# A change to a kernel

A Trainium2 kernel in raw Bass. Each change is traced through the code before it is run; then its result is given, and at the end why.

## The inputs

From the reference program:

~~~python
kernel_name = 'mk_lm_tower_d1_tok_ids768_r4_c03f96'
~~~

The reference program's inputs, by name, type and shape:

~~~text
x: int32 [8, 256]
mask_BS_f1_0: float32 [8, 256]
L0_tok_W3: float32 [64, 5, 3]
L0_tok_W5: float32 [64, 5, 5]
L0_tok_W7: float32 [64, 5, 7]
L0_tok_ln_gamma: float32 [192]
L0_tok_ln_beta: float32 [192]
L0_attn_Wq: float32 [192, 256]
L0_attn_Wk: float32 [192, 256]
L0_attn_Wv: float32 [192, 256]
L0_attn_Wo: float32 [256, 192]
L0_attn_Wg: float32 [192, 192]
L0_ffn_router_w: float32 [192, 8]
L0_ffn_w_gate: float32 [8, 192, 192]
L0_ffn_w_up: float32 [8, 192, 192]
L0_ffn_w_down: float32 [8, 192, 192]
L0_ffn_ws_gate: float32 [192, 768]
L0_ffn_ws_up: float32 [192, 768]
L0_ffn_ws_down: float32 [768, 192]
L0_ffn_sg_w: float32 [192, 1]
L0_ffn_sg_b: float32 [1]
~~~

## The kernel

This version passes the check below. Parts that the changes do not touch are left out, as marked.

~~~python
from contextlib import ExitStack
import concourse.bass as bass
import numpy as np
from concourse import mybir
F32 = mybir.dt.float32
F32R = mybir.dt.float32r
I32 = mybir.dt.int32
U32 = mybir.dt.uint32
ALU = mybir.AluOpType
AX = mybir.AxisListType
ACT = mybir.ActivationFunctionType
AX = mybir.AxisListType
P = 128
B, S, D = 8, 256, 192
TILES = B * S // P
GROUPS = 4
GT = TILES // GROUPS
GN = GT * P
D1 = D - P
HEADS, HD = 4, 64
TAPS, CLS = 7, 5
WIN = TAPS * CLS
EXPERTS, HID = 8, 192
# ... lines 24 to 26 left out
SHARED = 768
HTILES = SHARED // P
CHUNK = 2 * HID
CHUNKS = EXPERTS + 2 * SHARED // CHUNK
ROUTER = 32
WIN_LO = 64
UROWS = WIN_LO + WIN
def pieces(xt, blocks, cols, tok):
    for a, b in ((0, 0), (0, 1), (1, 0), (2, 2), (2, 3)):
        yield xt[:, a, tok], blocks[:, b, cols]
def tower(nc, windows, classes, conv_w, tok_mask, gamma, beta, w_qk, w_vg, w_o, ident_in, w_gu, w_dn, w_sdn,
          w_router, gate_bias, counting, out):
    ctx = ExitStack()
    with ctx:
        def sb(name, shape, dt=F32):
            return ctx.enter_context(nc.sbuf_tensor(name, shape, dt))
# ... lines 43 to 46 left out
        bank = [ctx.enter_context(nc.psum_tensor(f"bank{i}", [P, 512], F32)) for i in range(8)]
        h = sb("h", [P, TILES, D])
        ident = sb("ident", [P, P])
# ... lines 50 to 54 left out
        mean3 = sb("mean3", [P, TILES])
        rstd3 = sb("rstd3", [P, TILES])
        half_neg = sb("half_neg", [P, GT])
        zero = sb("zero", [P, D])
        wgu = sb("wgu", [P, 4, CHUNKS * CHUNK], F32R)
        stage = sb("stage", [P, LANES, 2, CHUNK])
        count = sb("count", [P, P + TILES + EXPERTS + SLOTS])
        below, steps = count[:, 0:P], count[:, P:P + TILES]
        desc, slot_no = count[:, P + TILES:P + TILES + EXPERTS], count[:, P + TILES + EXPERTS:]
        ones = sb("ones", [P, P])
        raw_r = sb("raw_r", [P, 2, ROUTER])
# ... lines 66 to 88 stand in the diff
        kphi = sa("kphi", [P, 2, GN])
        qz = sa("qz", [P, HEADS, GN])
        xp1 = sa("xp1", [P, 2, GN])
# ... lines 92 to 97 stand in the diff
        rec = sa("rec", [P, GT, HEADS, 1])
        recB = sa("recB", [P, GT, HEADS, HD])
        oT = sa("oT", [P, 2, GN])
# ... lines 101 to 110 stand in the diff
        gates = sb("gates", [P, 2, TILES])
        tmp = sb("tmp", [P, TILES, EXPERTS])
        tmp2 = sb("tmp2", [P, TILES, EXPERTS])
        one = sb("one", [P, TILES, 1])
        alpha = sb("alpha", [P, 2, TILES])
        taken = sb("taken", [P, TILES, EXPERTS])
        run = sb("run", [P, 2, EXPERTS + TILES, EXPERTS])
        wide = sb("wide", [P, EXPERTS, TILES])
        ends = sb("ends", [P, 3, 4 + EXPERTS])
        at_slot = sb("at_slot", [1, SLOTS, EXPERTS])
        expert_f = sb("expert_f", [1, SLOTS, 1])
# ... lines 122 to 129 stand in the diff
        hs = sb("hs", [P, LANES, HID])
        hsT = sb("hsT", [P, 2, LANES * P])
        ys = sb("ys", [P, LANES, D])
        back = [x3, wgu[:, 0, 0:TILES * D].bitcast(F32).rearrange("p (t d) -> p t d", d=D)]
# ... lines 134 to 142 left out
        s_mean = sem("s_mean")
# ... lines 144 to 152 left out
        s_rs = [sem(f"s_rs{k}") for k in range(3)]
# ... lines 154 to 166 left out
        s_pv = sem("s_pv")
        s_nd = sem("s_nd")
# ... lines 169 to 175 left out
        s_wog = sem("s_wog")
        s_res = sem("s_res")
# ... lines 178 to 182 left out
        s_wr = sem("s_wr")
        s_wdn = sem("s_wdn")
        s_x3 = sem("s_x3")
        s_T3 = sem("s_T3")
        s_hi3 = sem("s_hi3")
        s_lo3 = sem("s_lo3")
        s_lgT = sem("s_lgT")
        s_lgc = sem("s_lgc")
        s_lg = sem("s_lg")
        s_lgv = sem("s_lgv")
        s_r = sem("s_r")
        s_diff = sem("s_diff")
        s_exp = sem("s_exp")
        s_taken = sem("s_taken")
        s_cnt = sem("s_cnt")
# ... lines 198 to 200 left out
        s_sgu = sem("s_sgu")
        s_sg = sem("s_sg")
        s_hid = sem("s_hid")
        s_sdn = sem("s_sdn")
        s_shr = sem("s_shr")
# ... lines 206 to 220 left out
        def wait(eng, s, value):
            if not isinstance(value, int) or value > 0:
                eng.wait_ge(s, value)
# ... lines 224 to 234 left out
        def _(sp):
            sp.dma_start(cls[:, :], classes).then_inc(s_small, 16)
            sp.dma_start(ids[:, 0, :], windows[:, 0:GN]).then_inc(s_win0, 16)
            sp.dma_start(raw_qk, w_qk).then_inc(s_aw, 16)
            sp.dma_start(raw_vg, w_vg).then_inc(s_aw, 16)
            sp.dma_start(wo[:, :, :], w_o).then_inc(s_idn, 16)
            sp.dma_start(ids[:, 1, :], windows[:, GN:2 * GN]).then_inc(s_win, 16)
            sp.dma_start(count[:, :], counting).then_inc(s_cst, 16)
            sp.dma_start(raw_r[:, :, :], w_router).then_inc(s_cst, 16)
            sp.dma_start(gb[:, :], gate_bias).then_inc(s_cst, 16)
            sp.wait_ge(s_const, 1)
            sp.dma_start(sorted_x.rearrange("(s p) d -> p s d", p=P),
                         zero[:, :].unsqueeze(1).to_broadcast([P, SLOTS, D])).then_inc(s_zx, 16)
            sp.wait_ge(s_wlo, 2)
            for g in range(GROUPS):
                if g in (1, 2):
                    sp.wait_ge(s_oh, g)
                    sp.wait_ge(s_win, 16 * g)
                    sp.dma_start(ids[:, (g + 1) % 2, :], windows[:, (g + 1) * GN:(g + 2) * GN]).then_inc(s_win, 16)
                for j in range(LANES):
# ... lines 255 to 261 stand in the diff
                for j in range(LANES):
                    sp.dma_start(xs[:, odd, j, :], sorted_x[bass.ds((i * LANES + j) * P, P), :]
                                 ).then_inc(s_xl[odd * LANES + j], 16)
            def store(i):
                for j in range(LANES):
                    sp.wait_ge(s_ys, LANES * i + j + 1)
                    sp.dma_start(sorted_y[bass.ds((i * LANES + j) * P, P), :], ys[:, j, :]).then_inc(s_st[j], 16)
            sp.wait_ge(s_scat, 16 * 2 * TILES)
            load(0, 0)
            load(1, 1)
            sp.wait_ge(s_xT, 1)
            load(2, 0)
            with sp.Fori(0, (ROUNDS - 3) // 2) as n:
                for k in range(2):
                    sp.wait_ge(s_xT, 2 * n + k + 2)
# ... lines 277 to 280 left out
            for t in range(TILES):
                sp.wait_ge(s_sum, 2 * t + 2)
                sp.wait_ge(s_shr, t + 1)
                sp.dma_start(out[:, t * D:(t + 1) * D], h[:, t, :]).then_inc(s_out, 16)
            sp.wait_ge(s_out, 16 * TILES)
        @block.gpsimd
        def _(pool):
# ... lines 288 to 290 left out
            def rsqrt(k, g):
                pool.wait_ge(s_ve[k], g + 1)
                out = rstd[:, k, :] if k < 2 else rstd3[:, bass.ds(g * GT, GT)]
                var = var_eps[:, k, :] if k < 2 else var_eps3[:, bass.ds(g * GT, GT)]
                pool.tensor_tensor(out, var, half_neg[:, :], ALU.pow).then_inc(s_rs[k], 1)
# ... lines 296 to 300 left out
            def low_chunk(g, j):
                pool.wait_ge(s_ghi, LANES * g + j + 1)
                at = bass.ds((LANES * g + j) * CHUNK, CHUNK)
                pool.tensor_tensor(wgu[:, 1::2, at], stage[:, j, :, :], wgu[:, 0::2, at].bitcast(F32),
                                   ALU.subtract).then_inc(s_glo, 1)
            def attention(g, before, more):
                if before:
                    for j in range(LANES):
                        low_chunk(g - 1, j)
                if more:
                    rsqrt(0, g + 1)
                for n in range(8):
# ... lines 313 to 319 stand in the diff
            pool.memset(vp[:, :, :, :], 1.0).then_inc(s_const, 1)
            pool.memset(ones[:, :], 1.0).then_inc(s_const, 1)
            pool.wait_ge(s_whi, 2)
            pool.tensor_tensor(wvg[:, 1::2, :], raw_vg, wvg[:, 0::2, :].bitcast(F32), ALU.subtract).then_inc(s_wlo, 1)
            rsqrt(1, 0)
            attention(0, False, True)
# ... lines 326 to 334 stand in the diff
                for k in range(2):
                    pool.indirect_dma_start(out=sorted_x, out_offset=bass.IndirectOffsetOnAxis(
                        ap=pos[:, k, t:t + 1].bitcast(U32), axis=0), in_=x3[:, t, :], in_offset=None,
                        bounds_check=SLOTS * P - 1, oob_is_err=True).then_inc(s_scat, 16)
            for j in range(LANES):
                pool.wait_ge(s_st[j], 16 * ROUNDS)
            for t in range(TILES):
                for k in range(2):
                    pool.indirect_dma_start(out=back[k][:, t, :], out_offset=None, in_=sorted_y,
                                            in_offset=bass.IndirectOffsetOnAxis(
# ... lines 345 to 347 left out
        def _(act):
            act.dma_start(cw[:, :], conv_w).then_inc(s_small, 16)
            act.dma_start(msk[:, :], tok_mask).then_inc(s_msk, 16)
            act.dma_start(gam[:, :], gamma).then_inc(s_gb, 16)
            act.dma_start(bet[:, :], beta).then_inc(s_gb, 16)
            act.dma_start(ident[:, :], ident_in).then_inc(s_idn, 16)
            def embed(g):
                for t in range(GT):
                    if t % 2 == 0:
                        act.wait_ge(s_conv, 2 * g + t // 2 + 1)
                    act.activation(emb[:, t, :], bank[t // 2][:, (t % 2) * D:(t % 2 + 1) * D], ACT.Copy,
                                   scale=msk[:, bass.ds(g * GT + t, 1)]).then_inc(s_emb, 1)
            def high(g):
                act.wait_ge(s_T, g + 1)
                act.activation(xt[:, 0, :], bank[0][:, :], ACT.Copy).then_inc(s_hi, 1)
                act.activation(xt[0:D1, 2, :], bank[1][0:D1, :], ACT.Copy).then_inc(s_hi, 1)
            def feature_parts(g):
                for m in range(4):
                    act.wait_ge(s_proj, 8 * g + m + 1)
                    wait(act, s_phi, 6 * g + (-2, 0, 1, 3)[m])
                    act.activation(xp1[:, m % 2, :], bank[2 + m % 2][:, :], ACT.Copy, bias=1.0).then_inc(s_act, 1)
                    act.activation(ex[:, m % 2, :], bank[2 + m % 2][:, :], ACT.Exp).then_inc(s_act, 1)
            def values_gates(g):
                for t in range(GT):
                    act.wait_ge(s_proj, 8 * g + 5 + t)
                    b = bank[2 + t % 2]
                    v = vp[:, t, :, :].rearrange("p (a b) c -> p a (b c)", b=2)
                    for odd in range(2):
                        act.activation(v[:, :, 3 * HD * odd:3 * HD * odd + HD],
# ... lines 377 to 382 stand in the diff
                    if n >= 4:
                        act.wait_ge(s_pv, 8 * g + n - 3)
                    act.activation(sT[:, n % 4, :], bank[4 + n % 2][:, 0:384], ACT.Copy).then_inc(s_ev, 1)
                    if n >= 3 and n % 2:
                        numerators(g, n // 2 - 1)
                    if n == 6 and more:
# ... lines 389 to 395 stand in the diff
            def high_chunk(g, j):
                act.wait_ge(s_wst[j], 16 * g + 16)
                act.activation(wgu[:, 0::2, bass.ds((LANES * g + j) * CHUNK, CHUNK)], stage[:, j, :, :],
                               ACT.Copy).then_inc(s_ghi, 1)
            def attention(g, more):
                feature_parts(g)
                if more:
                    embed(g + 1)
                values_gates(g)
                heads(g, more)
            act.wait_ge(s_const, 1)
            act.activation(rstd3[:, 0:1], zero[:, 0:1], ACT.Exp)
# ... lines 408 to 410 left out
            act.activation(wqk[:, 0::2, :], raw_qk[:, :, :], ACT.Copy).then_inc(s_whi, 1)
            act.activation(wvg[:, 0::2, :], raw_vg[:, :, :], ACT.Copy).then_inc(s_whi, 1)
            high(0)
            act.wait_ge(s_const, 5)
# ... lines 415 to 449 stand in the diff
                act.wait_ge(s_xT, i + 1)
                act.activation(xst[:, 0, :], bank[0][:, 0:LANES * P], ACT.Copy).then_inc(s_xhi, 1)
                act.activation(xst[0:D1, 2, :], bank[1][0:D1, 0:LANES * P], ACT.Copy).then_inc(s_xhi, 1)
            def gate(i, j):
                act.wait_ge(s_gu, LANES * i + j + 1)
                act.activation(sgs[:, j, :], bank[2 + j][:, 0:HID], ACT.Silu).then_inc(s_si, 1)
            def results(i):
                for j in range(LANES):
# ... lines 458 to 460 left out
                    act.activation(ys[:, j, :], down_bank(j), ACT.Copy).then_inc(s_ys, 1)
            def round_(i, before, more):
# ... lines 463 to 470 left out
                act.activation(hsT[:, 0, :], bank[5][:, 0:LANES * P], ACT.Copy).then_inc(s_hTc, 1)
                act.activation(hsT[0:HID - P, 1, :], bank[6][0:HID - P, 0:LANES * P], ACT.Copy).then_inc(s_hTc, 1)
# ... lines 473 to 481 left out
        def _(dve):
# ... lines 483 to 485 left out
            def statistics(k, g, src, eps):
# ... lines 487 to 492 left out
                dve.tensor_scalar(var_eps[:, k, :] if k < 2 else var_eps3[:, bass.ds(g * GT, GT)], mv[:, k, :, 1], eps, None, ALU.add).then_inc(s_ve[k], 1)
                if k == 2:
                    dve.tensor_copy(mean3[:, bass.ds(g * GT, GT)], mv[:, k, :, 0]).then_inc(s_mean, 1)
            def embedding_norm(g, n):
                dve.wait_ge(s_rs[0], g + 1)
# ... lines 498 to 500 left out
                for t in range(GT):
                    dve.wait_ge(s_gam, GT * g + t + 1)
                    dve.scalar_tensor_tensor(out=tile_of(h, g, t)[:, 0, :], in0=emb[:, t, :],
                                             scalar=rstd[:, 0, t:t + 1],
                                             in1=bet[:, :], op0=ALU.mult, op1=ALU.add).then_inc(s_h0, 1)
                wait_apart(dve, s_h0, GT * g + GT)
            def normed(g):
                dve.wait_ge(s_rs[1], g + 1)
                for t in range(GT):
                    dve.tensor_scalar(xn[:, t, :], tile_of(h, g, t)[:, 0, :], mv[:, 1, t, 0:1], rstd[:, 1, t:t + 1],
                                      ALU.subtract, ALU.mult).then_inc(s_xn, 1)
            def low(g):
                dve.wait_ge(s_hi, 2 * g + 2)
                dve.tensor_tensor(xt[:, 1, :], bank[0][:, :], xt[:, 0, :].bitcast(F32), ALU.subtract).then_inc(s_lo, 1)
                dve.tensor_tensor(xt[D1:P, 2, :], bank[1][0:D1, :], xt[0:D1, 2, :].bitcast(F32),
                                  ALU.subtract).then_inc(s_lo, 1)
# ... lines 517 to 524 left out
            def reciprocals(g):
# ... lines 526 to 533 left out
                dve.tensor_copy(recB[:, :, :, :], rec[:, :, :, :].to_broadcast([P, GT, HEADS, HD])).then_inc(s_recB, 1)
            def divide(g):
                for hd in range(HEADS):
# ... lines 537 to 539 left out
                    dve.tensor_tensor(oT[r, hd // 2, :], bank[4 + hd // 2][r, :], numden[r, hd, :],
                                      ALU.mult).then_inc(s_nrm, 1)
            def residual(g):
                for t in range(GT):
# ... lines 544 to 546 left out
                    dve.scalar_tensor_tensor(out=gg, in0=gg, scalar=1.0,
                                             in1=b[:, (t % 2) * D:(t % 2 + 1) * D], op0=ALU.add,
                                             op1=ALU.mult).then_inc(s_wog, 1)
                for t in range(GT):
                    hh = tile_of(h, g, t)
# ... lines 552 to 557 stand in the diff
                    make_onehot(g + 1)
                features(g, 0)
                if before:
                    reciprocals(g - 1)
                features(g, 1)
                if before:
                    divide(g - 1)
# ... lines 565 to 572 stand in the diff
                    normed(g + 1)
                    low(g + 1)
                if before:
                    wait_apart(dve, s_res, GT * g)
                    statistics(2, g - 1, lambda t: tile_of(h, g - 1, t)[:, 0, :], 1e-5)
# ... lines 578 to 580 left out
            dve.tensor_copy(cwr[:, :], cw[:, :]).then_inc(s_cwr, 1)
            dve.wait_ge(s_cwr, 1)
            dve.tensor_tensor(cwr[WIN_LO:UROWS, :], cw[WIN_LO:UROWS, :], cwr[WIN_LO:UROWS, :].bitcast(F32),
                              ALU.subtract).then_inc(s_cwr, 1)
# ... lines 585 to 590 left out
            dve.tensor_tensor(wqk[:, 1::2, :], raw_qk[:, :, :], wqk[:, 0::2, :].bitcast(F32),
                              ALU.subtract).then_inc(s_wlo, 1)
            normed(0)
            low(0)
            dve.wait_ge(s_const, 5)
# ... lines 596 to 643 stand in the diff
                step(dve.tensor_tensor(tmp[:, :, :], prob[:, :, :], best[:, k, :, :].to_broadcast(all3), ALU.is_equal))
                step(dve.tensor_tensor(tmp[:, :, :], tmp[:, :, :], desc.unsqueeze(1).to_broadcast(all3), ALU.mult))
                step(dve.tensor_reduce(tmp2[:, :, 0], tmp[:, :, :], AX.X, ALU.max))
                step(dve.tensor_tensor(pick[:, k, :, :], tmp[:, :, :], tmp2[:, :, 0:1].to_broadcast(all3), ALU.is_equal))
            dve.wait_ge(s_lgv, GROUPS)
# ... lines 649 to 654 stand in the diff
            step(dve.tensor_reduce(best[:, 0, :, 0], prob[:, :, :], AX.X, ALU.add))
            step(dve.reciprocal(best[:, 1, :, 0], best[:, 0, :, 0]))
            step(dve.tensor_tensor(prob[:, :, :], prob[:, :, :], best[:, 1, :, :].to_broadcast(all3), ALU.mult))
            choose(0)
            step(dve.scalar_tensor_tensor(out=prob[:, :, :], in0=pick[:, 0, :, :], scalar=-2.0, in1=prob[:, :, :],
                                          op0=ALU.mult, op1=ALU.add))
            choose(1)
            dve.tensor_tensor(taken[:, :, :], pick[:, 0, :, :], pick[:, 1, :, :], ALU.add).then_inc(s_taken, 1)
            step(dve.tensor_scalar(alpha[:, 0, :], one[:, :, 0], 0.5, 0.5, ALU.mult, ALU.add))
            step(dve.tensor_scalar(alpha[:, 1, :], alpha[:, 0, :], -1.0, 1.0, ALU.mult, ALU.add))
            step(dve.tensor_tensor(tmp2[:, :, 1], best[:, 0, :, 0], best[:, 1, :, 0], ALU.add))
            step(dve.reciprocal(tmp2[:, :, 2], tmp2[:, :, 1]))
# ... lines 667 to 674 stand in the diff
                a, b = n % 2, 1 - n % 2
# ... lines 676 to 682 stand in the diff
            step(dve.tensor_reduce(ends[:, 0, 4:], wide[:, :, :], AX.X, ALU.add))
# ... lines 684 to 690 stand in the diff
            step(dve.tensor_tensor(tmp[:, :, :], bank[0][:, 0:P].rearrange("p (t e) -> p t e", t=TILES), tmp[:, :, :],
                                   ALU.add))
            for k in range(2):
# ... lines 694 to 706 stand in the diff
                        dve.wait_ge(s_sdn, 2 * g + t // 2 + 1)
                    n = GT * g + t
                    dve.scalar_tensor_tensor(out=h[:, n, :], in0=bank[6 + t // 2][:, (t % 2) * D:(t % 2 + 1) * D],
                                             scalar=alpha[:, 0, n:n + 1], in1=h[:, n, :], op0=ALU.mult,
                                             op1=ALU.add).then_inc(s_shr, 1)
            add_shared(0)
            for m in range(HTILES):
                shared_hidden(1, m)
# ... lines 715 to 717 left out
            def low_rows(i):
                dve.wait_ge(s_xhi, 2 * i + 2)
                dve.tensor_tensor(xst[:, 1, :], bank[0][:, 0:LANES * P], xst[:, 0, :].bitcast(F32),
                                  ALU.subtract).then_inc(s_xlo, 1)
                dve.tensor_tensor(xst[D1:P, 2, :], bank[1][0:D1, 0:LANES * P], xst[0:D1, 2, :].bitcast(F32),
                                  ALU.subtract).then_inc(s_xlo, 1)
            def round_(i, more):
                for j in range(LANES):
                    dve.wait_ge(s_si, LANES * i + j + 1)
                    dve.tensor_tensor(hs[:, j, :], bank[2 + j][:, HID:2 * HID], sgs[:, j, :],
                                      ALU.mult).then_inc(s_hs, 1)
# ... lines 729 to 734 left out
            def add_routed(t):
                dve.wait_ge(s_back[t], 32)
                for k in range(2):
                    if k:
                        dve.wait_ge(s_sum, 2 * t + 1)
                    dve.scalar_tensor_tensor(out=h[:, t, :], in0=back[k][:, t, :], scalar=gates[:, k, t:t + 1],
                                             in1=h[:, t, :], op0=ALU.mult, op1=ALU.add).then_inc(s_sum, 1)
# ... lines 742 to 753 left out
        def _(pe):
            def embed(g):
                pe.wait_ge(s_oh, g + 1)
                wait(pe, s_lo, 2 * g)
                for t in range(GT):
                    mm = pe.matmul(bank[t // 2][:, (t % 2) * D:(t % 2 + 1) * D], onehot[:, t * P:(t + 1) * P],
# ... lines 760 to 762 left out
            def transposes(g):
# ... lines 764 to 766 left out
                for t in range(GT):
                    mm = pe.transpose(bank[1][0:D1, t * P:(t + 1) * P], xn[:, t, P:D], ident[:, :])
                mm.then_inc(s_T, 1)
            def scores(g, n):
# ... lines 771 to 775 left out
                for kt in range(2):
                    o = b * S + kt * P
                    mm = pe.matmul(bank[4 + n % 2][:, kt * S:kt * S + S - kt * P], kphi[:, hd // 2, o:o + P],
                                   qz[:, hd, o:b * S + S], start=True, stop=True)
                mm.then_inc(s_sc, 1)
            def weighted(g, n):
# ... lines 782 to 785 left out
                for kt in range(2):
                    mm = pe.matmul(bank[6 + hd % 2][:, b * S + kt * P:b * S + S], vp[:, 2 * b + kt, hd, :],
                                   sT[:, n % 4, kt * S:kt * S + S - kt * P], start=kt == 0, stop=kt == 1)
                mm.then_inc(s_pv, 1)
            def denominators(g):
                for hd in range(HEADS):
                    wait_apart(pe, s_nd, 4 * g + hd + 1)
                    r = HD if hd % 2 == 0 else 0
                    for t in range(GT):
                        c = 384 + 2 * t + hd // 2
                        mm = pe.transpose(bank[4 + hd % 2][:, c:c + 1], numden[r:r + 1, hd, t * P:(t + 1) * P],
                                          ident[r:r + 1, r:r + 1])
                mm.then_inc(s_denT, 1)
            def spread(g):
                pe.wait_ge(s_recB, g + 1)
                for pair in range(2):
                    for t in range(GT):
                        mm = pe.transpose(bank[4 + pair][:, t * P:(t + 1) * P],
                                          recB[:, t, 2 * pair:2 * pair + 2, :].rearrange("p h c -> p (h c)"), ident[:, :])
                    mm.then_inc(s_recT, 1)
            def keys_queries(g, pair):
                if pair == 0:
                    pe.wait_ge(s_hi, 2 * g + 1)
                for m in (2 * pair, 2 * pair + 1):
                    if m < 2:
                        wait(pe, s_vg, 12 * g - 3 + 3 * m)
                    else:
                        pe.wait_ge(s_act, 8 * g + 2 * m - 2)
                    for k, (x, w) in enumerate(pieces(xt, wqk, slice(m * P, (m + 1) * P), slice(0, GN))):
                        if m == 0 and k in (2, 3):
                            pe.wait_ge(s_lo, 2 * g + k - 1)
                        mm = pe.matmul(bank[2 + m % 2][:, :], w, x, start=k == 0, stop=k == 4)
                    mm.then_inc(s_proj, 1)
            def values_gates(g):
                for t in range(GT):
# ... lines 821 to 824 left out
                    for k, (x, w) in enumerate(pieces(xt, wvg, slice(0, 448), slice(t * P, (t + 1) * P))):
                        mm = pe.matmul(bank[2 + t % 2][:, 0:448], x, w, start=k == 0, stop=k == 4)
                    mm.then_inc(s_proj, 1)
            def output(g, last):
                pe.wait_ge(s_nrm, 4 * g + 4)
                for t in range(GT):
                    if t % 2 == 0 and not last:
                        pe.wait_ge(s_vg, 12 * (g + 1) + (9, 12)[t // 2])
                    for k in range(2):
                        mm = pe.matmul(bank[2 + t // 2][:, (t % 2) * D:(t % 2 + 1) * D], oT[:, k, t * P:(t + 1) * P],
# ... lines 835 to 840 stand in the diff
                    denominators(g - 1)
                keys_queries(g, 1)
                if more:
                    embed(g + 1)
                if before:
                    spread(g - 1)
                values_gates(g)
                if before:
                    output(g - 1, False)
                for n in range(8):
# ... lines 851 to 856 stand in the diff
                        weighted(g, n - 2)
                weighted(g, 6)
                weighted(g, 7)
            pe.wait_ge(s_cwr, 2)
            embed(0)
            pe.wait_ge(s_idn, 32)
            transposes(0)
            pe.wait_ge(s_wlo, 2)
            pe.wait_ge(s_const, 5)
            attention(0, False, True)
# ... lines 867 to 934 stand in the diff
                shared_up(1, m)
            shared_down(1)
            for m in range(2):
                shared_up(2, m)
            def rows(i, odd, pair):
                for j in range(LANES):
                    pe.wait_ge(s_xl[odd * LANES + j], 16 * pair + 16)
                for j in range(LANES):
                    pe.transpose(bank[0][:, j * P:(j + 1) * P], xs[:, odd, j, 0:P], ident[:, :])
                for j in range(LANES):
                    mm = pe.transpose(bank[1][0:D1, j * P:(j + 1) * P], xs[:, odd, j, P:D], ident[:, :])
                mm.then_inc(s_xT, 1)
            def expert_of(i, j):
                return pe.value_load(expert[0:1, bass.ds(LANES * i + j, 1)], min_val=0, max_val=EXPERTS - 1)
            def up(i, j):
# ... lines 950 to 955 left out
                for n, (x, w) in enumerate(pieces(xst, wgu, bass.ds(e * CHUNK, CHUNK), slice(j * P, (j + 1) * P))):
                    mm = pe.matmul(bank[2 + j][:, 0:CHUNK], x, w, start=n == 0, stop=n == 4)
                mm.then_inc(s_gu, 1)
            def turn(i):
                for j in range(LANES):
                    pe.wait_ge(s_hs, LANES * i + j + 1)
                    pe.transpose(bank[5][:, j * P:(j + 1) * P], hs[:, j, 0:P], ident[:, :])
                    mm = pe.transpose(bank[6][0:HID - P, j * P:(j + 1) * P], hs[:, j, P:HID], ident[:, :])
                mm.then_inc(s_hT, 1)
            def down(i, more):
                for j in range(LANES):
# ... lines 967 to 971 left out
                    for k, r in ((0, P), (1, HID - P)):
                        mm = pe.matmul(down_bank(j), hsT[0:r, k, j * P:(j + 1) * P],
                                       wdn[0:r, bass.ds(e, 1), k, :].rearrange("p a d -> p (a d)"), start=k == 0, stop=k == 1)
                    mm.then_inc(s_dn, 1)
# ... lines 976 to 1000 left out
def lay_out(x, mask, W3, W5, W7, gamma, beta, Wq, Wk, Wv, Wo, Wg, router_w, w_gate, w_up, w_down, ws_gate,
# ... lines 1002 to 1024 left out
    router = np.zeros((D, ROUTER), router_w.dtype)
# ... lines 1026 to 1059 left out
~~~

## The check

Each version is built for the chip and then run in the instruction-level simulator with its race detector on. The run must end, and the outputs must be finite and agree with the reference within bounds. A version can fail by a data race, a semaphore race, a deadlock, NaN or inf, wrong values, a read of memory that it has not written, or a refusal by the build. The simulator fills memory that was never written with NaN and refuses most reads of bytes that still belong to an earlier tile. The race detector takes semaphore waits and drains, with what follows from them, as order. Queue order serves between TensorE's matmuls and transposes, except in the row-tile case below; on another engine it does not order a compute instruction's write after an earlier compute instruction's read, whatever the distance. It also counts as data races, when nothing orders them, two engines on one PSUM bank and 32-partition quadrant, reads included; two matmuls from different row tiles of one tiling mode into one bank and quadrant; and two Pool instructions in which different Q7 cores both read or both write the same 16 partitions, the cores being counted from each operand's start partition. A wait on an engine's compute instruction covers its earlier compute instructions. Most reads of SBUF or PSUM bytes last written under another tensor's name are refused, padding included.

## Change 1, to the kernel above

~~~diff
--- before.py
+++ after.py
@@ -66,23 +66,24 @@
         wr = sb("wr", [P, 4, ROUTER], F32R)
         gb = sb("gb", [P, 1])
         half_gb = sb("half_gb", [P, 1])
+        lgT = sb("lgT", [ROUTER, 2, GN])
+        lg = sb("lg", [P, TILES, EXPERTS + 1])
+        cls = sb("cls", [P, 1])
+        msk = sb("msk", [P, TILES])
         early = ExitStack()
         def sa(name, shape, dt=F32):
             return early.enter_context(nc.sbuf_tensor(name, shape, dt))
+        ids = sa("ids", [UROWS, 2, GN], I32)
+        onehot = sa("onehot", [UROWS, GN], F32R)
+        cw = sa("cw", [UROWS, D])
+        cwr = sa("cwr", [UROWS, D], F32R)
+        gam = sa("gam", [P, D])
+        bet = sa("bet", [P, D])
+        emb = sa("emb", [P, GT, D])
         xn = sa("xn", [P, GT, D])
         xt = sa("xt", [P, 3, GN], F32R)
         wqk = sa("wqk", [P, 4, 512], F32R)
         wvg = sa("wvg", [P, 4, 448], F32R)
-        wo = sa("wo", [P, 2, D])
-        ids = sa("ids", [UROWS, 2, GN], I32)
-        onehot = sa("onehot", [UROWS, GN], F32R)
-        cls = sa("cls", [P, 1])
-        cw = sa("cw", [UROWS, D])
-        cwr = sa("cwr", [UROWS, D], F32R)
-        msk = sa("msk", [P, TILES])
-        gam = sa("gam", [P, D])
-        bet = sa("bet", [P, D])
-        emb = sa("emb", [P, GT, D])
         raw_flat = stage[:, :, :, :].rearrange("p a b c -> p (a b c)")
         raw_qk = raw_flat[:, 0:1024].rearrange("p (k n) -> p k n", k=2)
         raw_vg = raw_flat[:, 1024:1920].rearrange("p (k n) -> p k n", k=2)
@@ -92,6 +93,7 @@
         ex = sa("ex", [P, 2, GN])
         vp = sa("vp", [P, GT, HEADS, P])
         sT = sa("sT", [P, 4, 384])
+        wo = sa("wo", [P, 2, D])
         gt = sa("gt", [P, 2, GT, D])
         numden = sa("numden", [P, HEADS, GN])
         den = sa("den", [P, GT, HEADS, 1])
@@ -101,10 +103,10 @@
         early.close()
         x3 = sb("x3", [P, TILES, D])
         x3t = sb("x3t", [P, 3, B * S], F32R)
+        hid = sb("hid", [P, HTILES, GN])
+        sg = sb("sg", [P, 2, GN])
         wdn = sb("wdn", [P, EXPERTS, 2, D])
         wsdn = sb("wsdn", [P, HTILES, D])
-        lgT = sb("lgT", [ROUTER, 2, GN])
-        lg = sb("lg", [P, TILES, EXPERTS + 1])
         prob = sb("prob", [P, TILES, EXPERTS])
         pick = sb("pick", [P, 2, TILES, EXPERTS])
         best = sb("best", [P, 2, TILES, 1])
@@ -122,8 +124,6 @@
         expert = sb("expert", [1, SLOTS], I32)
         pos_f = sb("pos_f", [P, 2, TILES])
         pos = sb("pos", [P, 2, TILES], I32)
-        sg = sb("sg", [P, 2, GN])
-        hid = sb("hid", [P, HTILES, GN])
         xs = sb("xs", [P, 2, LANES, D])
         xst = sb("xst", [P, 3, LANES * P], F32R)
         sgs = sb("sgs", [P, LANES, HID])
@@ -255,7 +255,7 @@
                     if g:
                         sp.wait_ge(s_glo, LANES * (g - 1) + j + 1)
                     sp.dma_start(stage[:, j, :, :], w_gu[:, LANES * g + j, :, :]).then_inc(s_wst[j], 16)
-            sp.wait_ge(s_res, TILES)
+            sp.wait_ge(s_pv, 8 * GROUPS)
             sp.dma_start(wsdn[:, :, :], w_sdn).then_inc(s_wdn, 16)
             sp.dma_start(wdn[:, :, :, :], w_dn).then_inc(s_wdn, 16)
             def load(i, odd):
@@ -313,7 +313,9 @@
                     affine(g, n)
                     if n == 3 and more:
                         rsqrt(1, g + 1)
-                if before:
+                    if n == 4 and not more:
+                        rsqrt(2, g - 1)
+                if before and more:
                     rsqrt(2, g - 1)
             pool.wait_ge(s_const, 2)
             rsqrt(0, 0)
@@ -326,9 +328,9 @@
             with pool.Fori(1, GROUPS - 1) as g:
                 attention(g, True, True)
             attention(GROUPS - 1, True, False)
-            rsqrt(2, GROUPS - 1)
             for j in range(LANES):
                 low_chunk(GROUPS - 1, j)
+            rsqrt(2, GROUPS - 1)
             pool.wait_ge(s_zx, 16)
             pool.wait_ge(s_pos, 1)
             for t in range(TILES):
@@ -377,6 +379,11 @@
                                        b[:, 0:256].rearrange("p (a b c) -> p a b c", a=2, b=2)[:, :, odd, :],
                                        ACT.Copy).then_inc(s_vg, 1)
                     act.activation(gate_of(g, t)[:, 0, :], b[:, 256:448], ACT.Tanh, scale=0.5).then_inc(s_vg, 1)
+            def high3(g):
+                act.wait_ge(s_T3, g + 1)
+                tok = slice(g * GN, (g + 1) * GN)
+                act.activation(x3t[:, 0, tok], bank[0][:, :], ACT.Copy).then_inc(s_hi3, 1)
+                act.activation(x3t[0:D1, 2, tok], bank[1][0:D1, :], ACT.Copy).then_inc(s_hi3, 1)
             def heads(g, more):
                 for n in range(8):
                     act.wait_ge(s_sc, 8 * g + n + 1)
@@ -389,7 +396,11 @@
                         high(g + 1)
                     if n in (1, 3, 5):
                         high_chunk(g, n // 2)
+                    if n in (4, 6) and not more:
+                        high3(n // 2 - 2)
                 numerators(g, 3)
+                if not more:
+                    high3(2)
             def numerators(g, hd):
                 act.wait_ge(s_pv, 8 * g + 2 * hd + 2)
                 act.activation(numden[:, hd, :], bank[6 + hd % 2][:, :], ACT.Copy).then_inc(s_nd, 1)
@@ -415,35 +426,31 @@
             attention(0, True)
             with act.Fori(1, GROUPS - 1) as g:
                 attention(g, True)
-            attention(GROUPS - 1, False)
             act.wait_ge(s_cst, 48)
             act.activation(wr[:, 0::2, :], raw_r[:, :, :], ACT.Copy).then_inc(s_wr, 1)
             act.activation(half_gb[:, :], gb[:, :], ACT.Copy, scale=0.5).then_inc(s_wr, 1)
-            def high3(g):
-                act.wait_ge(s_T3, g + 1)
-                tok = slice(g * GN, (g + 1) * GN)
-                act.activation(x3t[:, 0, tok], bank[0][:, :], ACT.Copy).then_inc(s_hi3, 1)
-                act.activation(x3t[0:D1, 2, tok], bank[1][0:D1, :], ACT.Copy).then_inc(s_hi3, 1)
+            attention(GROUPS - 1, False)
             def logits(g):
                 act.wait_ge(s_lgT, g + 1)
                 if g >= 2:
                     act.wait_ge(s_lg, g - 1)
-                act.activation(lgT[:, g % 2, :], bank[2 + g % 2][0:ROUTER, :], ACT.Copy).then_inc(s_lgc, 1)
-            for g in range(GROUPS + 1):
-                if g < GROUPS:
-                    high3(g)
-                if g >= 1:
-                    logits(g - 1)
-            act.wait_ge(s_wr, 3)
-            act.wait_ge(s_diff, 1)
-            act.activation(prob[:, :, :], tmp[:, :, :], ACT.Exp).then_inc(s_exp, 1)
-            act.activation(one[:, :, 0], lg[:, :, EXPERTS], ACT.Tanh, bias=half_gb[:, 0:1], scale=0.5).then_inc(s_exp, 1)
+                act.activation(lgT[:, g % 2, :], bank[6][0:ROUTER, :], ACT.Copy).then_inc(s_lgc, 1)
             def shared(g, first, behind):
                 for m in range(first, behind):
                     act.wait_ge(s_sgu, HTILES * g + m + 1)
                     wait(act, s_hid, HTILES * g + m - 1)
                     act.activation(sg[:, m % 2, :], bank[2 + 2 * (m % 2)][:, :], ACT.Silu).then_inc(s_sg, 1)
-            shared(0, 0, HTILES)
+            for g in range(GROUPS - 1):
+                logits(g)
+            shared(0, 0, 2)
+            high3(GROUPS - 1)
+            shared(0, 2, 3)
+            logits(GROUPS - 1)
+            shared(0, 3, 4)
+            act.wait_ge(s_diff, 1)
+            act.activation(prob[:, :, :], tmp[:, :, :], ACT.Exp).then_inc(s_exp, 1)
+            act.activation(one[:, :, 0], lg[:, :, EXPERTS], ACT.Tanh, bias=half_gb[:, 0:1], scale=0.5).then_inc(s_exp, 1)
+            shared(0, 4, HTILES)
             shared(1, 0, HTILES)
             shared(2, 0, 2)
             def high_rows(i):
@@ -552,6 +559,28 @@
                     dve.wait_ge(s_wog, 4 * g + t + 1)
                     dve.scalar_tensor_tensor(out=hh, in0=gate_of(g, t), scalar=0.5, in1=hh, op0=ALU.mult,
                                              op1=ALU.add).then_inc(s_res, 1)
+            def normed3(g):
+                dve.wait_ge(s_mean, g + 1)
+                dve.wait_ge(s_rs[2], g + 1)
+                for t in range(GT * g, GT * g + GT):
+                    dve.tensor_scalar(x3[:, t, :], h[:, t, :], mean3[:, t:t + 1], rstd3[:, t:t + 1], ALU.subtract,
+                                      ALU.mult).then_inc(s_x3, 1)
+            def low3(g):
+                dve.wait_ge(s_hi3, 2 * g + 2)
+                tok = slice(g * GN, (g + 1) * GN)
+                dve.tensor_tensor(x3t[:, 1, tok], bank[0][:, :], x3t[:, 0, tok].bitcast(F32),
+                                  ALU.subtract).then_inc(s_lo3, 1)
+                dve.tensor_tensor(x3t[D1:P, 2, tok], bank[1][0:D1, :], x3t[0:D1, 2, tok].bitcast(F32),
+                                  ALU.subtract).then_inc(s_lo3, 1)
+            def logits(g):
+                dve.wait_ge(s_lg, g + 1)
+                dve.tensor_copy(lg[:, g * GT:(g + 1) * GT, :],
+                                bank[7][:, 0:GT * ROUTER].rearrange("p (t c) -> p t c", t=GT)[:, :, 0:EXPERTS + 1]
+                                ).then_inc(s_lgv, 1)
+            def shared_hidden(g, m):
+                dve.wait_ge(s_sg, HTILES * g + m + 1)
+                dve.tensor_tensor(hid[:, m, :], bank[3 + 2 * (m % 2)][:, :], sg[:, m % 2, :],
+                                  ALU.mult).then_inc(s_hid, 1)
             def attention(g, before, more):
                 if more:
                     dve.wait_ge(s_win, 16 * g + 16)
@@ -565,8 +594,12 @@
                 if more:
                     wait_apart(dve, s_emb, GT * (g + 2))
                     statistics(0, g + 1, lambda t: emb[:, t, :], 1e-12)
+                if not more:
+                    normed3(0)
                 if before:
                     residual(g - 1)
+                if not more:
+                    normed3(1)
                 if more:
                     embedding_norm(g + 1, 0)
                     statistics(1, g + 1, lambda t: tile_of(h, g + 1, t)[:, 0, :], 1e-5)
@@ -596,48 +629,32 @@
             attention(0, False, True)
             with dve.Fori(1, GROUPS - 1) as g:
                 attention(g, True, True)
+            dve.wait_ge(s_wr, 2)
+            dve.tensor_tensor(wr[:, 1::2, :], raw_r[:, :, :], wr[:, 0::2, :].bitcast(F32), ALU.subtract).then_inc(s_wr, 1)
             attention(GROUPS - 1, True, False)
+            low3(0)
+            normed3(2)
+            low3(1)
+            low3(2)
             reciprocals(GROUPS - 1)
             divide(GROUPS - 1)
+            logits(0)
             residual(GROUPS - 1)
+            logits(1)
             dve.wait_ge(s_res, GT * GROUPS)
             statistics(2, GROUPS - 1, lambda t: tile_of(h, GROUPS - 1, t)[:, 0, :], 1e-5)
-            def normed3(g):
-                dve.wait_ge(s_mean, g + 1)
-                dve.wait_ge(s_rs[2], g + 1)
-                for t in range(GT * g, GT * g + GT):
-                    dve.tensor_scalar(x3[:, t, :], h[:, t, :], mean3[:, t:t + 1], rstd3[:, t:t + 1], ALU.subtract,
-                                      ALU.mult).then_inc(s_x3, 1)
-            def low3(g):
-                dve.wait_ge(s_hi3, 2 * g + 2)
-                tok = slice(g * GN, (g + 1) * GN)
-                dve.tensor_tensor(x3t[:, 1, tok], bank[0][:, :], x3t[:, 0, tok].bitcast(F32),
-                                  ALU.subtract).then_inc(s_lo3, 1)
-                dve.tensor_tensor(x3t[D1:P, 2, tok], bank[1][0:D1, :], x3t[0:D1, 2, tok].bitcast(F32),
-                                  ALU.subtract).then_inc(s_lo3, 1)
-            def logits(g):
-                dve.wait_ge(s_lg, g + 1)
-                dve.tensor_copy(lg[:, g * GT:(g + 1) * GT, :],
-                                bank[4][:, 0:GT * ROUTER].rearrange("p (t c) -> p t c", t=GT)[:, :, 0:EXPERTS + 1]
-                                ).then_inc(s_lgv, 1)
-            for g in range(GROUPS):
-                normed3(g)
-            dve.wait_ge(s_wr, 2)
-            dve.tensor_tensor(wr[:, 1::2, :], raw_r[:, :, :], wr[:, 0::2, :].bitcast(F32), ALU.subtract).then_inc(s_wr, 1)
-            for g in range(GROUPS):
-                low3(g)
-                if g >= 1:
-                    logits(g - 1)
+            shared_hidden(0, 0)
+            logits(2)
+            normed3(GROUPS - 1)
+            shared_hidden(0, 1)
+            low3(GROUPS - 1)
+            shared_hidden(0, 2)
             logits(GROUPS - 1)
             chain = [0]
             def step(ins):
                 chain[0] += 1
                 ins.then_inc(s_r, 1)
                 dve.wait_ge(s_r, chain[0])
-            def shared_hidden(g, m):
-                dve.wait_ge(s_sg, HTILES * g + m + 1)
-                dve.tensor_tensor(hid[:, m, :], bank[3 + 2 * (m % 2)][:, :], sg[:, m % 2, :],
-                                  ALU.mult).then_inc(s_hid, 1)
             all3 = [P, TILES, EXPERTS]
             def choose(k):
                 step(dve.tensor_reduce(best[:, k, :, 0], prob[:, :, :], AX.X, ALU.max))
@@ -649,6 +666,7 @@
             step(dve.tensor_reduce(best[:, 0, :, 0], lg[:, :, 0:EXPERTS], AX.X, ALU.max))
             dve.tensor_tensor(tmp[:, :, :], lg[:, :, 0:EXPERTS], best[:, 0, :, :].to_broadcast(all3),
                               ALU.subtract).then_inc(s_diff, 1)
+            shared_hidden(0, 3)
             step(dve.memset(run[:, :, :, :], 0.0))
             step(dve.memset(ends[:, :, :], 0.0))
             dve.wait_ge(s_exp, 2)
@@ -667,8 +685,8 @@
             step(dve.tensor_tensor(tmp2[:, :, 3], tmp2[:, :, 2], alpha[:, 1, :], ALU.mult))
             for k in range(2):
                 step(dve.tensor_tensor(gates[:, k, :], best[:, k, :, 0], tmp2[:, :, 3], ALU.mult))
-            shared_hidden(0, 0)
-            shared_hidden(0, 1)
+            shared_hidden(0, 4)
+            shared_hidden(0, 5)
             dve.wait_ge(s_cnt, 1)
             step(dve.tensor_copy(run[:, 0, EXPERTS:, :], bank[0][:, P:2 * P].rearrange("p (t e) -> p t e", t=TILES)))
             for n, d in enumerate((1, 2, 4, 8)):
@@ -676,7 +694,6 @@
                 step(dve.tensor_tensor(run[:, b, EXPERTS:, :], run[:, a, EXPERTS:, :],
                                        run[:, a, EXPERTS - d:EXPERTS - d + TILES, :], ALU.add))
             total = run[:, 0, EXPERTS + TILES - 1, :]
-            shared_hidden(0, 2)
             wide3 = [P, EXPERTS, TILES]
             step(dve.tensor_tensor(wide[:, :, :], total.unsqueeze(2).to_broadcast(wide3),
                                    steps.unsqueeze(1).to_broadcast(wide3), ALU.is_gt))
@@ -684,7 +701,6 @@
             for n, d in enumerate((1, 2, 4)):
                 a, b = n % 2, 1 - n % 2
                 step(dve.tensor_tensor(ends[:, b, 4:], ends[:, a, 4:], ends[:, a, 4 - d:4 - d + EXPERTS], ALU.add))
-            shared_hidden(0, 3)
             step(dve.scalar_tensor_tensor(out=tmp[:, :, :], in0=ends[:, 1, 3:3 + EXPERTS].unsqueeze(1).to_broadcast(all3),
                                           scalar=float(P), in1=run[:, 0, EXPERTS - 1:EXPERTS - 1 + TILES, :],
                                           op0=ALU.mult, op1=ALU.add))
@@ -694,13 +710,11 @@
                 step(dve.tensor_tensor(tmp2[:, :, :], tmp[:, :, :], pick[:, k, :, :], ALU.mult))
                 step(dve.tensor_reduce(pos_f[:, k, :], tmp2[:, :, :], AX.X, ALU.add))
             dve.tensor_copy(pos[:, :, :], pos_f[:, :, :]).then_inc(s_pos, 1)
-            shared_hidden(0, 4)
             slot3 = [1, SLOTS, EXPERTS]
             step(dve.tensor_tensor(at_slot[:, :, :], slot_no[0:1, :].unsqueeze(2).to_broadcast(slot3),
                                    ends[0:1, 1, 4:].unsqueeze(1).to_broadcast(slot3), ALU.is_ge))
             step(dve.tensor_reduce(expert_f[:, :, 0], at_slot[:, :, :], AX.X, ALU.add))
             dve.tensor_scalar(expert[:, :], expert_f[:, :, 0], float(EXPERTS - 1), None, ALU.min).then_inc(s_eid, 1)
-            shared_hidden(0, 5)
             def add_shared(g):
                 for t in range(GT):
                     if t % 2 == 0:
@@ -835,6 +849,49 @@
                                        wo[:, k, :], start=k == 0, stop=k == 1)
                     if t % 2:
                         mm.then_inc(s_wo, 1)
+            def transposes3(g):
+                pe.wait_ge(s_x3, GT * g + GT)
+                wait(pe, s_lo3, 2 * g)
+                for t in range(GT):
+                    pe.transpose(bank[0][:, t * P:(t + 1) * P], x3[:, g * GT + t, 0:P], ident[:, :])
+                for t in range(GT):
+                    mm = pe.transpose(bank[1][0:D1, t * P:(t + 1) * P], x3[:, g * GT + t, P:D], ident[:, :])
+                mm.then_inc(s_T3, 1)
+            def router(g):
+                pe.wait_ge(s_lo3, 2 * g + 2)
+                wait(pe, s_lgc, g)
+                for k, (x, w) in enumerate(pieces(x3t, wr, slice(0, ROUTER), slice(g * GN, (g + 1) * GN))):
+                    mm = pe.matmul(bank[6][0:ROUTER, :], w, x, start=k == 0, stop=k == 4)
+                mm.then_inc(s_lgT, 1)
+            def logits(g):
+                pe.wait_ge(s_lgc, g + 1)
+                wait(pe, s_lgv, g)
+                for t in range(GT):
+                    mm = pe.transpose(bank[7][:, t * ROUTER:(t + 1) * ROUTER], lgT[:, g % 2, t * P:(t + 1) * P],
+                                      ident[0:ROUTER, 0:ROUTER])
+                mm.then_inc(s_lg, 1)
+            def counts():
+                pe.wait_ge(s_taken, 1)
+                m = taken[:, :, :].rearrange("p t e -> p (t e)")
+                pe.matmul(bank[0][:, 0:P], below, m, start=True, stop=True)
+                pe.matmul(bank[0][:, P:2 * P], ones[:, :], m, start=True, stop=True).then_inc(s_cnt, 1)
+            def shared_up(g, m):
+                if not isinstance(g, int) or g or m >= 2:
+                    pe.wait_ge(s_hid, HTILES * g + m - 1)
+                for k in range(2):
+                    c = EXPERTS * CHUNK + k * SHARED + m * P
+                    for n, (x, w) in enumerate(pieces(x3t, wgu, slice(c, c + P), bass.ds(g * GN, GN))):
+                        mm = pe.matmul(bank[2 + 2 * (m % 2) + k][:, :], w, x, start=n == 0, stop=n == 4)
+                mm.then_inc(s_sgu, 1)
+            def shared_down(g):
+                pe.wait_ge(s_hid, HTILES * g + HTILES)
+                wait(pe, s_shr, GT * g)
+                for t in range(GT):
+                    for m in range(HTILES):
+                        mm = pe.matmul(bank[6 + t // 2][:, (t % 2) * D:(t % 2 + 1) * D], hid[:, m, t * P:(t + 1) * P],
+                                       wsdn[:, m, :], start=m == 0, stop=m == HTILES - 1)
+                    if t % 2:
+                        mm.then_inc(s_sdn, 1)
             def attention(g, before, more):
                 keys_queries(g, 0)
                 if before:
@@ -851,6 +908,8 @@
                     scores(g, n)
                     if n == 6 and more:
                         transposes(g + 1)
+                    if n in (2, 4) and not more:
+                        transposes3(n // 2 - 1)
                     if n >= 2:
                         if n == 2:
                             pe.wait_ge(s_vg, 12 * g + 12)
@@ -867,68 +926,30 @@
             with pe.Fori(1, GROUPS - 1) as g:
                 attention(g, True, True)
             attention(GROUPS - 1, True, False)
+            transposes3(2)
+            pe.wait_ge(s_wr, 3)
+            router(0)
             denominators(GROUPS - 1)
+            router(1)
             spread(GROUPS - 1)
+            logits(0)
+            router(2)
             output(GROUPS - 1, True)
-            def transposes3(g):
-                pe.wait_ge(s_x3, GT * g + GT)
-                wait(pe, s_lo3, 2 * g)
-                for t in range(GT):
-                    pe.transpose(bank[0][:, t * P:(t + 1) * P], x3[:, g * GT + t, 0:P], ident[:, :])
-                for t in range(GT):
-                    mm = pe.transpose(bank[1][0:D1, t * P:(t + 1) * P], x3[:, g * GT + t, P:D], ident[:, :])
-                mm.then_inc(s_T3, 1)
-            def router(g):
-                pe.wait_ge(s_lo3, 2 * g + 2)
-                if g >= 2:
-                    pe.wait_ge(s_lgc, g - 1)
-                for k, (x, w) in enumerate(pieces(x3t, wr, slice(0, ROUTER), slice(g * GN, (g + 1) * GN))):
-                    mm = pe.matmul(bank[2 + g % 2][0:ROUTER, :], w, x, start=k == 0, stop=k == 4)
-                mm.then_inc(s_lgT, 1)
-            def logits(g):
-                pe.wait_ge(s_lgc, g + 1)
-                wait(pe, s_lgv, g)
-                for t in range(GT):
-                    mm = pe.transpose(bank[4][:, t * ROUTER:(t + 1) * ROUTER], lgT[:, g % 2, t * P:(t + 1) * P],
-                                      ident[0:ROUTER, 0:ROUTER])
-                mm.then_inc(s_lg, 1)
-            for g in range(GROUPS + 2):
-                if g < GROUPS:
-                    transposes3(g)
-                if g == 1:
-                    pe.wait_ge(s_wr, 3)
-                if 1 <= g <= GROUPS:
-                    router(g - 1)
-                if g >= 2:
-                    logits(g - 2)
-            def counts():
-                pe.wait_ge(s_taken, 1)
-                m = taken[:, :, :].rearrange("p t e -> p (t e)")
-                pe.matmul(bank[0][:, 0:P], below, m, start=True, stop=True)
-                pe.matmul(bank[0][:, P:2 * P], ones[:, :], m, start=True, stop=True).then_inc(s_cnt, 1)
-            def shared_up(g, m):
-                if not isinstance(g, int) or g or m >= 2:
-                    pe.wait_ge(s_hid, HTILES * g + m - 1)
-                for k in range(2):
-                    c = EXPERTS * CHUNK + k * SHARED + m * P
-                    for n, (x, w) in enumerate(pieces(x3t, wgu, slice(c, c + P), bass.ds(g * GN, GN))):
-                        mm = pe.matmul(bank[2 + 2 * (m % 2) + k][:, :], w, x, start=n == 0, stop=n == 4)
-                mm.then_inc(s_sgu, 1)
-            def shared_down(g):
-                pe.wait_ge(s_hid, HTILES * g + HTILES)
-                wait(pe, s_shr, GT * g)
-                for t in range(GT):
-                    for m in range(HTILES):
-                        mm = pe.matmul(bank[6 + t // 2][:, (t % 2) * D:(t % 2 + 1) * D], hid[:, m, t * P:(t + 1) * P],
-                                       wsdn[:, m, :], start=m == 0, stop=m == HTILES - 1)
-                    if t % 2:
-                        mm.then_inc(s_sdn, 1)
+            logits(1)
             pe.wait_ge(s_glo, CHUNKS)
+            pe.wait_ge(s_wog, TILES)
+            shared_up(0, 0)
+            shared_up(0, 1)
+            logits(2)
+            transposes3(GROUPS - 1)
+            shared_up(0, 2)
+            router(GROUPS - 1)
+            shared_up(0, 3)
+            logits(GROUPS - 1)
+            shared_up(0, 4)
+            shared_up(0, 5)
             pe.wait_ge(s_lgv, GROUPS)
-            for m in range(HTILES):
-                shared_up(0, m)
-                if m == 1:
-                    counts()
+            counts()
             pe.wait_ge(s_wdn, 32)
             shared_down(0)
             for m in range(HTILES):
~~~

### Trace

1. Hunks in order.
   - SBUF: `lgT`, `lg`, `cls`, `msk` become permanent. The early arena is reordered (`ids` first, `wo` after `sT`). `hid`, `sg` move behind `x3t`.
   - SP: `wsdn`/`wdn` loads wait `s_pv` 32 instead of `s_res` 16.
   - Pool: `rsqrt(2, 2)` moves to n == 4 of the last group; `rsqrt(2, 3)` moves behind the low chunks.
   - ACT: `high3(0..2)` go inside the last `heads`; `wr`/`half_gb` go before the last attention; `lgT` is copied from bank 6; `shared` is interleaved with `logits`.
   - DVE: `normed3(0)`, `normed3(1)` go into the last attention; `low3`, `logits`, `shared_hidden` are interleaved; logits are read from bank 7.
   - PE: `transposes3(0)`, `transposes3(1)` come at n = 2, 4; router goes to bank 6, logits to bank 7; `counts` moves last.

2. Early layout in bytes: `ids` 0-4096, `onehot` -6144, `cw` -6912, `cwr` -7680, `gam` -8448, `bet` -9216, `emb` -12288, `xn` -15360, `xt` -21504, `wqk` -29696, `wvg` -36864, `kphi` -40960, `qz` -49152, `xp1` -53248, `ex` -57344, `vp` -65536, `sT` -71680, `wo` -73216. Late: `x3` 0-12288, `x3t` -36864, `hid` -49152, `sg` -53248, `wdn` -65536, `wsdn` -70144. The late arena loses the 4672 B of `lgT` and `lg` that the permanent part gains, so no meaningful growth appears.

3. Does `x3` overwrite live bytes during group 3? `normed3(0)` and `normed3(1)` cover 0-6144, that is `ids` and `onehot`. The last one-hot (group 3) is made in attention(2) and read by PE `embed(3)`. DVE then passed `wait_apart(dve, s_emb, GT * (g + 2))` = 16, which follows `s_conv`. `normed3(2)` covers `cw`, `cwr`, `gam`, `bet`; `embedding_norm` ends with a wait on `s_h0` 16. Both uses are closed.

4. Does `x3t` overwrite live weights? `high3(0)` writes 12288-14336 (`xn`) and 28672-30720 (`wqk`/`wvg`). It waits `s_T3` 1, incremented by a PE transpose issued after `values_gates(3)`, and a wait on it covers earlier PE reads. DVE's last `xt` read is before `s_lo` 8, which PE waits for in `keys_queries(3, 0)`. `low3` follows through `s_hi3`. Closed.

5. `hid` over `kphi`/`qz` and `sg` over `xp1`: first writes follow `s_sgu` 1. PE's `shared_up(0, 0)` follows `scores` in queue order and `pe.wait_ge(s_wog, TILES)` = 16, behind DVE's feature reads. `wdn`/`wsdn` over `ex`, `vp`, `sT` wait `s_pv` 32, after `weighted(3, 7)`. That covers PE's reads; DVE's `ex` reads come before `divide(2)`, whose `s_nrm` 12 PE waits for in `output(2)`.

6. Is there a deadlock in group 3?
   - PE n=2: `transposes3(0)` needs `s_x3` 4, from DVE `normed3(0)`, which needs `s_mean` 1 and `s_rs[2]` 1, both from group 1.
   - ACT n=4: `high3(0)`.
   - PE n=4: `transposes3(1)` needs `s_lo3` 2, from `low3(0)` after DVE's attention(3). That attention needs only PE's `output(2)`, which precedes scores.
   - `normed3(2)` needs `s_rs[2]` 3, from pool after affine n=4, fed by ACT's n=4 copy, issued before `high3(0)`.
   - ACT n=6 `high3(1)` needs `s_T3` 2; then `low3(1)`; then PE `transposes3(2)` with `s_x3` 12 and `s_lo3` 4; then ACT `high3(2)`. The chain progresses.

7. Banks 0 and 1: `transposes3(0)` follows `s_lo` 8, so `high(3)` and `low(3)` have read them. Later uses carry `wait(pe, s_lo3, 2 * g)`. `counts` into bank 0 follows router(3)'s `s_lo3` 8. Closed.

8. Bank 6: who read it last before `router(0)`? ACT's `numerators(3, 2)` reads `bank[6 + hd % 2][:, :]`, all 128 partitions, at ACT n = 7: `numerators(g, n // 2 - 1)` follows the n = 7 `sT` copy. It increments `s_nd` to 15. `numerators(3, 3)` reads bank 7 and makes 16.

9. What orders `router(0)`, which writes `bank[6][0:ROUTER, :]`, after that read? PE's queue is `weighted(3, 6)`, `weighted(3, 7)`, `transposes3(2)`, `pe.wait_ge(s_wr, 3)`, `router(0)`.
   - `transposes3(2)` waits `s_lo3` 4, meaning `low3(1)`, meaning `s_hi3` 4, meaning ACT's n = 6. That is before the n = 7 numerator.
   - `s_x3` 12 leads to pool n = 4 and DVE, earlier still.
   - `s_wr` 3 was reached before attention(3).
   - `router(0)` waits `s_lo3` 2, and `wait(pe, s_lgc, 0)` emits nothing.
   - `weighted(3, 7)` depends on the n = 7 `sT` copy, whose `s_ev` increment precedes `numerators(3, 2)` on ACT and so does not cover it.

10. Could the waits of `weighted` cover it? Its waits (lines 782-785) are left out. Heads 2 and 3 use banks 6 and 7; `weighted(3, 6)` and `weighted(3, 7)` write bank 7, whose earlier reader is `numerators(3, 1)`, `s_nd` 14. Bank reuse requires no 15 there. The first printed wait that covers 15 is in `denominators(3)`, `wait_apart(pe, s_nd, 4 * g + hd + 1)`, and it now comes after `router(0)`. In the old order `denominators` came before any router matmul.

11. So a PE write and an ACT read share bank 6, partitions 0-31, with no chain between them on the printed lines. The Trainium skill's PSUM page says two engines on one bank and quadrant are not arbitrated and raise a collision. The check counts this as a race, and the bytes themselves overlap.

12. Bank 7: `logits(0)` comes after `denominators(3)`, whose last wait is `s_nd` 16, so `numerators(3, 3)` is closed. `router(1)` waits `s_lgc` 1 for bank 6. Banks 2 and 3 in `shared_up(0, 0)` wait `s_wog` 16; banks 4 and 5 follow `divide(3)` through `s_nrm` 16 in `output`.

13. Tail order: PE `shared_up(0, 2)` needs `s_hid` 1; `router(3)` needs `s_lo3` 8, which DVE gives before `shared_hidden(0, 2)`; `shared_up(0, 5)` needs `s_hid` 4, given after `s_diff`, whose `s_lgv` 4 follows `logits(3)`, issued earlier. No cycle. The dropped ACT wait `s_wr` 3 is replaced through `s_diff`, behind DVE's `s_wr` 2.

14. Weighing: layout, tail and group-3 chains hold. The one open place is `router(0)` on bank 6 against `numerators(3, 2)`; only an unseen and otherwise unneeded wait in `weighted` would close it. The forecast is a data race, reported in bank 6.

Verdict before the run: it fails with a data race (chance of passing: 21 in 100).

### Result

The version failed with a data race.

~~~text
PsumBankConflict: PSUM bank conflict (core 0): PE WRITE(bank6) and the earlier Activation READ(bank6) both use PSUM bank 6, partitions 0-31, and nothing orders them: the earlier instruction is Activation instruction #177 and engine PE is only synchronized with Activation instructions through #176.
Prior Instruction I-1069 : ACT Activation wait:S[s_pv]>=30 out=[dt.float32@numden_set+1024:[[2048, 128], [1, 512]]] in=[dt.float32@bank6_set:[[512, 128], [1, 512]], 0, 1, 0] func=ActivationFunctionType.Copy  update:S[s_nd]++1
Current Instruction I-2592 :  PE Matmult wait:S[s_lo3]>=2 out=[dt.float32@bank6_set:[[512, 32], [1, 512]]] in=[dt.float32r@x3t_set:[[6144, 128], [1, 512]], dt.float32r@wr_set:[[128, 128], [1, 32]]] start_tensor_calc=True stop_tensor_calc=False tile_size=(128, 32) tile_position=(0, 0) 
~~~

## Trying a fix

Step 9 found this fault: Activation #177, waiting `s_pv` 30, is `numerators(3, 2)`, whose increment makes `s_nd` 15. The PE matmul waiting `s_lo3` 2 is `router(0)`, synchronized only through #176. It needs an `s_nd` wait; 16 also covers `numerators(3, 3)`.

~~~diff
--- before.py
+++ after.py
@@ -929,4 +929,5 @@
             transposes3(2)
             pe.wait_ge(s_wr, 3)
+            pe.wait_ge(s_nd, HEADS * GROUPS)
             router(0)
             denominators(GROUPS - 1)
~~~

The wait for `s_nd` 16 puts both last numerator reads before `router(0)` writes bank 6. It cannot close a cycle: `numerators(3, 3)` needs only `s_pv` 32, from `weighted(3, 7)`, issued earlier on PE. Sixteen is the final count, so no increment is left uncounted. `router(1)` and later ones already wait on `s_lgc`. The remaining risk is a second fault in the new arena overlaps, resting on left-out waits. Chance of passing: 84 in 100.

The patched version passed the check.

The run confirms the cause: with PE ordered behind the numerator copies, the check passes; the patched version was not run on a chip. The patch cures the fault but adds more order than needed: 15 covers the bank 6 read. Waiting for 16 gives up `router(0)`'s possible overlap with `numerators(3, 3)`, which reads bank 7. A wait for 15 on the same line would keep it; the increment to 16 follows the one to 15 on ACT, so leaving it uncounted is safe. "needs only `s_pv` 32" holds for its own wait; ACT's queue also puts `high3(1)` ahead, and its `s_T3` 2 comes from `transposes3(1)`, likewise issued earlier on PE.

## Why change 1 failed

The rule comes from the message and from the Trainium skill's PSUM page: two engines on one bank and quadrant must be ordered. Before the change `denominators(GROUPS - 1)` came ahead of every router matmul, and the router wrote banks 2 and 3. A chip is exposed too: by that page a collision gives an error and mostly wrong reads, and a router result that landed first would overwrite head 2's numerators in partitions 0-31. Neither outcome was run on a chip.

The trace in hindsight. Steps 8 to 10 decided it, and they hold. Step 10 rested on the left-out waits of `weighted`; the message settles that they do not cover the read. Step 6 rested on the unprinted body of `affine`. The patched version keeps the layout, the group 3 chains and the tail order, so its pass settles that doubt for the simulator. No second fault showed.

To carry over. When a matmul is moved ahead of a call that held waits, or is given another PSUM bank, find the last access of each other engine to that bank and its quadrants, and check that the order before the matmul covers that access itself, not merely an earlier instruction on the same engine.
